# Input terms placed by TensorE limited to the last image, with the matching TensorE, ScalarE and GpSimd schedule changes

A Trainium2 kernel in raw Bass, reviewed for correctness before it was run.

## The reference

~~~python
import numpy as np
import jax
import jax.numpy as jnp
def _softmax(x, axis=-1):
    return jax.nn.softmax(x, axis=axis)
def _gelu(x):
    return jax.nn.gelu(x, approximate=True)
def _silu(x):
    return jax.nn.silu(x)
def _sigmoid(x):
    return jax.nn.sigmoid(x)
def _layernorm(x, axis=-1, eps=1e-05):
    m = jnp.mean(x, axis=axis, keepdims=True)
    v = jnp.var(x, axis=axis, keepdims=True)
    return (x - m) / jnp.sqrt(v + eps)
def _scatter_add(tgt, idx, src, axis=0):
    return tgt.at[idx].add(src)
def _segment_sum(src, seg, n):
    return jax.ops.segment_sum(src, seg, n)
kernel_name = 'mk_vit_tower_postln_d1_tok_img256_r4_55465c'
def setup_inputs(seed: int=0):
    np.random.seed(seed)
    _w = jnp.asarray
    def _rec_inputs():
        import jax
        import jax.numpy as jnp
        _rk = jax.random.key(seed)
        x = 7.22013e-05 + 1.00017 * jax.random.normal(jax.random.fold_in(_rk, 1), (4, 1, 1024, 64), jnp.float32)
        return x
    x = _rec_inputs()
    def _L0_tok_setup():
        import jax, jax.numpy as jnp
        import numpy as np
        T, D_IN, D_INT, D_OUT, B = (1024, 64, 64, 64, 8)
        key = jax.random.key(seed)
        ks = jax.random.split(key, 12)
        s_in = 1.0 / np.sqrt(D_IN)
        s_int = 1.0 / np.sqrt(D_INT)
        return {'x_batched': jax.random.normal(ks[0], (B, 1, T, D_IN), dtype=jnp.float32), 'd_gamma_batched': jax.random.uniform(ks[1], (T, T), dtype=jnp.float32), 'Wq': jax.random.uniform(ks[2], (D_IN, D_INT), jnp.float32, -s_in, s_in), 'bq': jax.random.uniform(ks[3], (D_INT,), jnp.float32, -s_in, s_in), 'Wk': jax.random.uniform(ks[4], (D_IN, D_INT), jnp.float32, -s_in, s_in), 'bk': jax.random.uniform(ks[5], (D_INT,), jnp.float32, -s_in, s_in), 'Wv': jax.random.uniform(ks[6], (D_IN, D_INT), jnp.float32, -s_in, s_in), 'bv': jax.random.uniform(ks[7], (D_INT,), jnp.float32, -s_in, s_in), 'Wo': jax.random.uniform(ks[8], (D_INT, D_OUT), jnp.float32, -s_int, s_int), 'bo': jax.random.uniform(ks[9], (D_OUT,), jnp.float32, -s_int, s_int), 'prelu_a': jnp.float32(0.25)}
    _L0_tok_all = _L0_tok_setup()
    _L0_tok_in = {k: v for k, v in _L0_tok_all.items() if k in ('d_gamma_batched', 'Wq', 'bq', 'Wk', 'bk', 'Wv', 'bv', 'Wo', 'bo', 'prelu_a')}
    del _L0_tok_all
    def _L0_attn_setup():
        import jax, jax.numpy as jnp
        import numpy as np
        B, T, D = (4, 1024, 64)
        EXPAND, D_STATE = (2, 16)
        INNER = D * EXPAND
        key = jax.random.key(seed)
        ks = jax.random.split(key, 8)
        s = 0.02
        return {'x': jax.random.normal(ks[0], (B, T, D), jnp.float32), 'W_in': jax.random.normal(ks[1], (D, 2 * INNER), jnp.float32) * s, 'b_in': jnp.zeros((2 * INNER,), jnp.float32), 'W_conv': jax.random.normal(ks[2], (INNER, INNER), jnp.float32) * s, 'b_conv': jnp.zeros((INNER,), jnp.float32), 'A_log': jax.random.normal(ks[3], (INNER, D_STATE), jnp.float32) * 0.01, 'W_bc': jax.random.normal(ks[4], (INNER, 2 * D_STATE), jnp.float32) * s, 'b_bc': jnp.zeros((2 * D_STATE,), jnp.float32), 'W_dt': jax.random.normal(ks[5], (INNER, INNER), jnp.float32) * s, 'b_dt': jnp.zeros((INNER,), jnp.float32), 'W_out': jax.random.normal(ks[6], (INNER, D), jnp.float32) * s, 'b_out': jnp.zeros((D,), jnp.float32)}
    _L0_attn_all = _L0_attn_setup()
    _L0_attn_in = {k: v for k, v in _L0_attn_all.items() if k in ('W_in', 'b_in', 'W_conv', 'b_conv', 'A_log', 'W_bc', 'b_bc', 'W_dt', 'b_dt', 'W_out', 'b_out')}
    del _L0_attn_all
    def _L0_ffn_setup():
        import jax, jax.numpy as jnp
        import numpy as np
        B, T, IN_DIM = (64, 64, 64)
        HID, OUT_DIM = (128, 64)
        N_LAYERS, N_EXPERTS, N_SHARED = (2, 16, 1)
        key = jax.random.key(seed)
        ks = jax.random.split(key, 10)
        s = 0.02
        x = jax.random.normal(ks[0], (B, T, IN_DIM), dtype=jnp.float32)
        route_id = jax.random.randint(ks[1], (B,), 0, N_EXPERTS)
        Wi = jax.random.normal(ks[2], (HID, IN_DIM), dtype=jnp.float32) * s
        bi = jnp.zeros((HID,), dtype=jnp.float32)
        Wr = jax.random.normal(ks[3], (N_LAYERS, N_EXPERTS, HID, HID), dtype=jnp.float32) * s
        br = jax.random.normal(ks[4], (N_LAYERS, N_EXPERTS, HID), dtype=jnp.float32) * s
        Ws = jax.random.normal(ks[5], (N_LAYERS, N_SHARED, HID, HID), dtype=jnp.float32) * s
        bs = jax.random.normal(ks[6], (N_LAYERS, N_SHARED, HID), dtype=jnp.float32) * s
        Wo = jax.random.normal(ks[7], (OUT_DIM, HID), dtype=jnp.float32) * s
        bo = jnp.zeros((OUT_DIM,), dtype=jnp.float32)
        return {'x': x, 'route_id': route_id, 'Wi': Wi, 'bi': bi, 'Wr': Wr, 'br': br, 'Ws': Ws, 'bs': bs, 'Wo': Wo, 'bo': bo}
    _L0_ffn_all = _L0_ffn_setup()
    _L0_ffn_in = {k: v for k, v in _L0_ffn_all.items() if k in ('route_id', 'Wi', 'bi', 'Wr', 'br', 'Ws', 'bs', 'Wo', 'bo')}
    del _L0_ffn_all
    return {'x': x, 'L0_tok_d_gamma_batched': _L0_tok_in['d_gamma_batched'], 'L0_tok_Wq': _L0_tok_in['Wq'], 'L0_tok_bq': _L0_tok_in['bq'], 'L0_tok_Wk': _L0_tok_in['Wk'], 'L0_tok_bk': _L0_tok_in['bk'], 'L0_tok_Wv': _L0_tok_in['Wv'], 'L0_tok_bv': _L0_tok_in['bv'], 'L0_tok_Wo': _L0_tok_in['Wo'], 'L0_tok_bo': _L0_tok_in['bo'], 'L0_tok_prelu_a': _L0_tok_in['prelu_a'], 'L0_attn_W_in': _L0_attn_in['W_in'], 'L0_attn_b_in': _L0_attn_in['b_in'], 'L0_attn_W_conv': _L0_attn_in['W_conv'], 'L0_attn_b_conv': _L0_attn_in['b_conv'], 'L0_attn_A_log': _L0_attn_in['A_log'], 'L0_attn_W_bc': _L0_attn_in['W_bc'], 'L0_attn_b_bc': _L0_attn_in['b_bc'], 'L0_attn_W_dt': _L0_attn_in['W_dt'], 'L0_attn_b_dt': _L0_attn_in['b_dt'], 'L0_attn_W_out': _L0_attn_in['W_out'], 'L0_attn_b_out': _L0_attn_in['b_out'], 'L0_ffn_route_id': _L0_ffn_in['route_id'], 'L0_ffn_Wi': _L0_ffn_in['Wi'], 'L0_ffn_bi': _L0_ffn_in['bi'], 'L0_ffn_Wr': _L0_ffn_in['Wr'], 'L0_ffn_br': _L0_ffn_in['br'], 'L0_ffn_Ws': _L0_ffn_in['Ws'], 'L0_ffn_bs': _L0_ffn_in['bs'], 'L0_ffn_Wo': _L0_ffn_in['Wo'], 'L0_ffn_bo': _L0_ffn_in['bo']}
def reference(x, L0_tok_d_gamma_batched, L0_tok_Wq, L0_tok_bq, L0_tok_Wk, L0_tok_bk, L0_tok_Wv, L0_tok_bv, L0_tok_Wo, L0_tok_bo, L0_tok_prelu_a, L0_attn_W_in, L0_attn_b_in, L0_attn_W_conv, L0_attn_b_conv, L0_attn_A_log, L0_attn_W_bc, L0_attn_b_bc, L0_attn_W_dt, L0_attn_b_dt, L0_attn_W_out, L0_attn_b_out, L0_ffn_route_id, L0_ffn_Wi, L0_ffn_bi, L0_ffn_Wr, L0_ffn_br, L0_ffn_Ws, L0_ffn_bs, L0_ffn_Wo, L0_ffn_bo):
    import jax
    import jax.numpy as jnp
    def _L0_tok_ref(x_batched, d_gamma_batched, Wq, bq, Wk, bk, Wv, bv, Wo, bo, prelu_a):
        import jax, jax.numpy as jnp
        import numpy as np
        T, D_IN, D_INT, D_OUT, B = (1024, 64, 64, 64, 8)
        x = x_batched.reshape(x_batched.shape[0], T, D_IN)
        q = x @ Wq + bq
        k = x @ Wk + bk
        v = x @ Wv + bv
        scores = jnp.einsum('btd,bsd->bts', q, k)
        retained = jnp.einsum('bts,bsd->btd', d_gamma_batched * scores, v)
        y = retained @ Wo + bo
        out = jnp.where(y >= 0, y, prelu_a * y)
        return out
    def _L0_attn_ref(x, W_in, b_in, W_conv, b_conv, A_log, W_bc, b_bc, W_dt, b_dt, W_out, b_out):
        import jax, jax.numpy as jnp
        import numpy as np
        B, T, D = (4, 1024, 64)
        EXPAND, D_STATE = (2, 16)
        INNER = D * EXPAND
        x_proj = x @ W_in + b_in
        x_main, x_gate = jnp.split(x_proj, 2, axis=-1)
        x_conv = jax.nn.silu(x_main @ W_conv + b_conv)
        A = -jnp.exp(A_log)
        x_bc = x_conv @ W_bc + b_bc
        B_proj, C_proj = jnp.split(x_bc, 2, axis=-1)
        dt = jax.nn.softplus(x_conv @ W_dt + b_dt)
        def scan_step(h, inputs):
            x_t, dt_t, B_t, C_t = inputs
            A_bar = jnp.exp(dt_t[..., None] * A)
            B_bar = dt_t[..., None] * B_t[:, None, :]
            h_new = A_bar * h + B_bar * x_t[..., None]
            y_t = (h_new * C_t[:, None, :]).sum(axis=-1)
            return (h_new, y_t)
        tm = lambda a: jnp.swapaxes(a, 0, 1)
        h0 = jnp.zeros((x.shape[0], INNER, D_STATE), x_conv.dtype)
        _, y_seq = jax.lax.scan(scan_step, h0, (tm(x_conv), tm(dt), tm(B_proj), tm(C_proj)))
        y = jnp.swapaxes(y_seq, 0, 1)
        y = y * jax.nn.silu(x_gate)
        return y @ W_out + b_out
    def _L0_ffn_ref(x, route_id, Wi, bi, Wr, br, Ws, bs, Wo, bo):
        import jax, jax.numpy as jnp
        import numpy as np
        B, T, IN_DIM = (64, 64, 64)
        HID, OUT_DIM = (128, 64)
        N_LAYERS, N_EXPERTS, N_SHARED = (2, 16, 1)
        flat = x.reshape(-1, x.shape[-1])
        n_tok = flat.shape[0]
        route = jnp.repeat(route_id, n_tok // route_id.shape[0])
        h = jax.nn.relu(flat @ Wi.T + bi)
        n_layers, n_experts = (Wr.shape[0], Wr.shape[1])
        for l in range(n_layers):
            shared = (jnp.einsum('nd,shd->snh', h, Ws[l]) + bs[l][:, None, :]).mean(axis=0)
            routed = jnp.zeros_like(h)
            for e in range(n_experts):
                ye = h @ Wr[l, e].T + br[l, e]
                routed = routed + jnp.where((route == e)[:, None], ye, 0.0)
            h = jax.nn.relu(shared + routed + h)
        out = h @ Wo.T + bo
        return out.reshape(*x.shape[:-1], out.shape[-1])
    h = _L0_tok_ref(x, L0_tok_d_gamma_batched, L0_tok_Wq, L0_tok_bq, L0_tok_Wk, L0_tok_bk, L0_tok_Wv, L0_tok_bv, L0_tok_Wo, L0_tok_bo, L0_tok_prelu_a)
    h = _layernorm(h + _L0_attn_ref(h, L0_attn_W_in, L0_attn_b_in, L0_attn_W_conv, L0_attn_b_conv, L0_attn_A_log, L0_attn_W_bc, L0_attn_b_bc, L0_attn_W_dt, L0_attn_b_dt, L0_attn_W_out, L0_attn_b_out), axis=-1)
    h = _layernorm(h + _L0_ffn_ref(h, L0_ffn_route_id, L0_ffn_Wi, L0_ffn_bi, L0_ffn_Wr, L0_ffn_br, L0_ffn_Ws, L0_ffn_bs, L0_ffn_Wo, L0_ffn_bo), axis=-1)
    return h
_drawn_inputs = setup_inputs
def setup_inputs(seed=0):
    import zlib
    import numpy as np
    out = dict(_drawn_inputs(seed))
    spreads = {'L0_attn_b_in': (0.0, 0.8),
     'L0_attn_b_conv': (0.0, 0.8),
     'L0_attn_b_bc': (0.0, 0.8),
     'L0_attn_b_dt': (0.0, 0.8),
     'L0_attn_b_out': (0.0, 2.0),
     'L0_ffn_bi': (0.0, 0.498),
     'L0_ffn_bo': (0.0, 0.1)}
    factors = {'L0_tok_bo': 8.0,
     'L0_attn_W_in': 4.143,
     'L0_attn_W_conv': 5.052,
     'L0_attn_A_log': 27.121,
     'L0_attn_W_bc': 4.727,
     'L0_attn_W_dt': 8.0,
     'L0_attn_W_out': 4.169,
     'L0_ffn_Wi': 2.729,
     'L0_ffn_Wr': 7.148,
     'L0_ffn_br': 8.0,
     'L0_ffn_Ws': 7.238,
     'L0_ffn_bs': 8.0}
    for name, (base, spread) in spreads.items():
        noise = np.random.default_rng([zlib.crc32(name.encode()), seed]).standard_normal(out[name].shape)
        drawn = base * np.exp(spread * noise) if base else spread * noise
        out[name] = jnp.asarray(drawn.astype(out[name].dtype))
    for name, factor in factors.items():
        out[name] = (out[name] * factor).astype(out[name].dtype)
    return out
~~~

## The kernel before

This version failed with a data race:

~~~text
RaceCondition: Single-core race (core 0)
WRITE(ln_x) without proper synchronization with prior op READ(ln_x) which is DVE instruction #38, but this WRITE is only synchronized with DVE instructions through #35.
Prior Instruction I-4155 : DVE TensorCopy wait:S[biases_split]>=2 out=[dt.bfloat16@bias_w_set+8192:[[256, 32], [1, 256]]] in=[dt.float32@ln_x_set+16384:[[512, 32], [1, 256]]]  update:S[biases_split]++1
Current Instruction I-2955 : ACT Activation wait:S[transposed_bc_full]>=1 out=[dt.float32@ln_x_set:[[512, 128], [1, 256]]] in=[dt.float32@tail_set:[[512, 128], [1, 256]], 0, 1, 0] func=ActivationFunctionType.Copy  update:S[transposed_bc_read]++1
~~~

Parts that the change does not touch are left out, as marked.

~~~python
from collections import namedtuple
from contextlib import ExitStack
import concourse.bass as bass
from concourse import mybir
F32 = mybir.dt.float32
BF16 = mybir.dt.bfloat16
I32 = mybir.dt.int32
ALU = mybir.AluOpType
ACT = mybir.ActivationFunctionType
AX = mybir.AxisListType
P = 128
IMAGES = 4
T = 1024
D = 64
INNER = 128
STATES = 16
HID = 128
EXPERTS = 16
LAYERS = 2
HALF = T // 2
TILES = T // P
GROUPS = 64
GROUPS_IMG = GROUPS // IMAGES
GROUP = T // GROUPS_IMG
STEPS = STATES
EPS = 1e-5
SPLIT = (IMAGES - 1,)
Job = namedtuple("Job", "image state first halves at")
JOBS = []
for _b in range(IMAGES):
    for _first in (0, HALF) if _b in SPLIT else (0,):
        for _s in range(STATES):
            _halves = 1 if _b in SPLIT else 2
            JOBS.append(Job(_b, _s, _first, _halves, JOBS[-1].at + JOBS[-1].halves if JOBS else 0))
TOTAL = 2 * STATES * IMAGES
JOB_OF = {job.at + i: q for q, job in enumerate(JOBS) for i in range(job.halves)}
PLACED_STATES = {0: (3, 5, 7), IMAGES - 1: (2, 4, 6, 8, 10, 12, 14)}
PLACED_JOBS = [q for q, job in enumerate(JOBS) if job.state in PLACED_STATES.get(job.image, ())]
VECTOR_JOBS = [q for q, job in enumerate(JOBS) if job.state in ((0, 4, 8, 10, 14) if job.image not in SPLIT else (0, 5, 11))]
KEPT_JOBS = sorted(VECTOR_JOBS + PLACED_JOBS)
GPSIMD_JOBS = [q for q in range(len(JOBS)) if q not in KEPT_JOBS]
LAST_JOB = len(JOBS) - 1
FIRST_WORK_USES, WORK_USES = 12, 22
SIDE_BC, SIDE_Q, SIDE_K0, SIDE_V, SIDE_K1 = range(5)
SIDE_USES = 5
SIDE_AT = {11: SIDE_Q, 12: SIDE_K0, 13: SIDE_V, 14: SIDE_K1}
USE_YT, USE_OUT1, USE_VAR1, USE_F0, USE_L1, USE_L2, USE_OUT2, USE_VAR2, USE_ROWS = 0, 2, 3, 4, 6, 8, 10, 11, 12
TAIL_USES = 13
TAIL_SETUP = 3
EARLY, LATE = 0, 1
RESIDUAL, REST, WHOLE = range(3)
TAIL_FILL = {
    (2, EARLY): ((USE_YT, WHOLE),), (2, LATE): ((USE_YT + 1, WHOLE),), (3, LATE): ((USE_OUT1, RESIDUAL),),
    (4, LATE): ((USE_OUT1, REST),), (5, LATE): ((USE_VAR1, WHOLE),), (6, LATE): ((USE_F0, WHOLE),),
    (7, LATE): ((USE_F0 + 1, WHOLE),), (8, LATE): ((USE_L1, WHOLE),), (9, LATE): ((USE_L1 + 1, WHOLE),),
    (11, LATE): ((USE_L2, WHOLE),), (12, LATE): ((USE_L2 + 1, WHOLE),), (13, LATE): ((USE_OUT2, RESIDUAL),),
    (14, LATE): ((USE_OUT2, REST),), (15, LATE): ((USE_VAR2, WHOLE),), (17, EARLY): ((USE_ROWS, WHOLE),),
}
ACT_TAIL = {4: USE_OUT1, 5: USE_VAR1, 6: USE_F0, 7: USE_F0 + 1, 14: USE_OUT2, 15: USE_VAR2, 17: USE_ROWS}
DVE_TAIL = {2: USE_YT, 3: USE_YT + 1, 6: USE_VAR1, 8: USE_L1, 11: USE_L1 + 1, 12: USE_L2, 13: USE_L2 + 1, 16: USE_VAR2}
TAIL_FROM = {
    USE_OUT1: (USE_YT, USE_YT + 1), USE_L1: (USE_F0,), USE_L1 + 1: (USE_F0 + 1,), USE_L2: (USE_L1,),
    USE_L2 + 1: (USE_L1 + 1,), USE_OUT2: (USE_L2, USE_L2 + 1),
}
ALONE = IMAGES - 1
LAST_STEPS = 19
TAIL_AT = (2, 3, 4, 5, 6, 7, 9, 10, 12, 13, 14, 15, 17, 18, 19, 20, 21, 22, 23)
RELUS = (USE_L1, USE_L1 + 1, USE_L2, USE_L2 + 1)
HALF_PE = {20: "y", 21: "out1", 22: "var1", 24: "f", 25: "layer1", 27: "layer2", 28: "out2", 29: "var2", 31: "rows"}
HALF_ACT = {20: "y", 22: "square1", 23: "log1", 24: "f", 26: "layer1", 28: "layer2", 29: "square2", 30: "log2", 31: "rows"}
HALF_DVE = {21: "y", 23: "var1", 30: "var2"}
FULL_Y, FULL_OUT1, FULL_VAR1, FULL_F, FULL_L1, FULL_L2, FULL_OUT2, FULL_VAR2, FULL_ROWS = 1, 3, 4, 5, 7, 9, 11, 12, 13
F_YG, F_IN, F_L1, F_L2 = 1, 2, 3, 4
WARM_FROM, WARM_TO = 2, 20
BIAS_ROWS = 96
BIAS_STEPS = 6
PACK = [
# ... lines 78 to 83 left out
PACK_AT = {}
PACK_COLS = 0
# ... lines 86 to 88 left out
PACK_FIRST = PACK_AT["ident"][0]
def vit_layer(nc, xT, gammaT, packed, routed_w, route, out):
    with ExitStack() as ctx:
        def sb(name, shape, dt=F32):
            return ctx.enter_context(nc.sbuf_tensor(name, shape, dt))
        def ps(name, shape):
            return ctx.enter_context(nc.psum_tensor(name, shape, F32))
        def sem(name):
            return ctx.enter_context(nc.semaphore(name))
# ... lines 98 to 156 left out
        bc_dram = nc.dram_tensor("bc_dram", (IMAGES, 2 * STATES, T), F32, kind="Internal").ap()
# ... lines 158 to 207 left out
        side_read = sem("side_bank_read")
        s_bias = sem("biases_split")
        gv_done = sem("mixed_used")
        prelu_part = sem("prelu_parts")
# ... lines 212 to 231 left out
        PHASES = range(-1, IMAGES + 2)
        def parts(p, n):
            k = STEPS * p + n
            if 0 <= p < IMAGES and p in SPLIT:
                return [(2 * k, 2 * k + 1), (2 * k + 1, 2 * k + 2)]
            return [(2 * k, 2 * k + 2)]
# ... lines 238 to 246 left out
        def step_of(p, n):
            head = p + 1 if p + 1 < IMAGES else None
            following = p + 2 if p + 2 < IMAGES else None
            return head, following, STEPS * p + n
        def scanned(k):
            return 0 <= k < STEPS * IMAGES
        def end_of(q):
            return JOBS[q].at + JOBS[q].halves
        def begun(low, high):
            return [q for q, job in enumerate(JOBS) if low <= job.at < high]
        def ended(low, high):
            return [q for q in range(len(JOBS)) if low < end_of(q) <= high]
        def own_limit(at):
            if at + 2 < 0:
                return 0
            return end_of(JOB_OF[at + 2]) if at + 2 < TOTAL else TOTAL
        def on_vector(q):
            return q in VECTOR_JOBS
        def vector_made(q):
            return sum(JOBS[s].halves for s in VECTOR_JOBS if s < q)
        def gpsimd_made(q):
            return sum(JOBS[s].halves for s in GPSIMD_JOBS if s < q)
        def kept_made(q):
            return sum(JOBS[s].halves for s in KEPT_JOBS if s < q)
        def placed_made(q):
            return sum(JOBS[s].halves for s in PLACED_JOBS if s < q)
        def placed_left(q):
            earlier = [s for s in PLACED_JOBS if s < q and (JOBS[q].halves == 2 or JOBS[s].halves == 2
                                                            or placed_made(s) % 2 == placed_made(q) % 2)]
            return placed_made(earlier[-1]) + JOBS[earlier[-1]].halves if earlier else 0
        def order_of_placed(b):
            return sorted(PLACED_STATES).index(b)
        def job_with(made, jobs, piece):
            return [q for q in jobs if made(q) <= piece < made(q) + JOBS[q].halves][0]
        def halved(q):
            return JOBS[q].halves == 2 and JOBS[q].state >= TILES - 1
        def ub_made(q):
            return (ub_own, vector_made(q) + JOBS[q].halves) if on_vector(q) else (ub_ready, gpsimd_made(q) + JOBS[q].halves)
        def b_loads(k):
            return 16 * sum(s % 3 == k % 3 and any(q not in PLACED_JOBS for q in begun(2 * s, 2 * s + 2)) for s in range(k + 1))
        def ring(at, halves):
            return slice(at % 6 * HALF, (at % 6 + halves) * HALF)
# ... lines 289 to 324 left out
        def _(sp):
# ... lines 326 to 332 left out
            def rows(k, row0):
                b, n = k // STEPS, k % STEPS
                if b not in SPLIT:
                    return bc_dram[b, row0 + n, :].partition_broadcast(P)
                first, s = HALF * (n // TILES), 2 * (n % TILES)
# ... lines 338 to 345 left out
            def load_b(k):
# ... lines 347 to 349 left out
                if k >= 3:
                    for q in begun(2 * (k - 3), 2 * (k - 2)):
                        if q not in PLACED_JOBS:
                            sp.wait_ge(*ub_made(q))
                wanted = [q for q in begun(2 * k, 2 * k + 2) if q not in PLACED_JOBS]
                if b in SPLIT and len(wanted) == 1:
                    job = JOBS[wanted[0]]
# ... lines 357 to 373 left out
            for p in PHASES:
                for n in range(STEPS):
                    head, following, k = step_of(p, n)
                    if head is not None and n == 11:
                        sp.wait_ge(side_read, side_use(head, SIDE_BC) + 1)
                        for i in range(4):
# ... lines 380 to 383 left out
                    if scanned(k + 2):
                        load_c(k + 2)
                    if n == STEPS - 1 and p + 3 < IMAGES:
                        if head == 0:
                            sp.wait_ge(next_full, 4)
# ... lines 389 to 419 left out
        def _(pe):
# ... lines 421 to 528 left out
            def states_out(q):
# ... lines 530 to 532 left out
                else:
                    pe.wait_ge(hc_ready, end_of(q))
                if job.state == 0 and job.image:
                    pe.wait_ge(y_read, job.image)
                for c in range(job.halves * TILES // 2):
                    at, to = job.at % 6 * HALF + c * P, job.first + c * P
# ... lines 539 to 552 left out
            def transpose_u(b):
# ... lines 554 to 556 left out
                for i in range(2):
# ... lines 558 to 568 left out
                    mm.then_inc(u_t_full, 1)
            def place_terms(q):
                job = JOBS[q]
                pe.wait_ge(term_ready, placed_made(q) + job.halves)
                pe.wait_ge(scan_done, job.at + job.halves - 2)
                rows_sb = placed_rows[job.image][placed_made(q) % 2]
                for c in range(job.halves * TILES // 2):
                    at = two_banks(job.at, job.halves).start + c * P
# ... lines 577 to 586 left out
            def last_part(b, n, half_step):
                for use, part in TAIL_FILL.get((n, half_step), ()):
# ... lines 589 to 614 left out
                    elif use in (USE_L1, USE_L1 + 1, USE_L2, USE_L2 + 1):
                        layer, i = (use - USE_L1) // 2, (use - USE_L1) % 2
                        if b == 0 and use == USE_L1:
                            pe.wait_ge(s_bias, BIAS_STEPS)
                            pe.wait_ge(s_rt, 3)
                        if layer == 0:
# ... lines 621 to 707 left out
                if part == "rows":
                    pe.wait_ge(half_out[g], 2)
                    for c in range(TILES // 4):
                        mm = nc.tensor.transpose(bank_a[:, c * P:(c + 1) * P], half_y[g][:, c * P:(c + 1) * P], ident)
                    mm.then_inc(full, 1)
            def centred_weights():
                pe.wait_ge(tail_read, 2)
                pe.wait_ge(s_pack2, 16)
                centre64 = const("centre", D)[:, 0:D]
                nc.tensor.matmul(tail[:, 128:192], const("w_out_t", D), centre64, start=True, stop=True)
                nc.tensor.matmul(tail[:, 192:256], const("w_o_t", D), centre64, start=True, stop=True)
                nc.tensor.matmul(tail[:, 256:257], const("centre"), const("b_out"), start=True, stop=True)
                mm = nc.tensor.matmul(tail[:, 257:258], const("centre"), const("b_o"), start=True, stop=True)
                mm.then_inc(tail_full, 1)
            first_projections()
            scores(0, 0)
            first_values()
            folded_weights()
            for p in range(-1, IMAGES):
                for n in range(STEPS):
                    head, following, k = step_of(p, n)
                    for b, m in last_steps(p, n, 0):
                        last_part(b, m, EARLY)
                    if head is not None and n + 1 < TILES:
                        scores(head, n + 1)
                    if head is not None and n < TILES:
                        retention(head, n)
                    for i, (start, end) in enumerate(parts(p, n)):
                        if i:
                            for b, m in last_steps(p, n, i):
                                last_part(b, m, EARLY)
                        if p == ALONE and WARM_FROM <= 2 * n + i < WARM_TO:
                            if 2 * n + i == WARM_FROM:
                                pe.wait_ge(u_t_read, 2 * order_of_placed(ALONE) + 2)
                            keep_warm(work[:, HALF:T], 1)
                        if p == ALONE and 2 * n + i >= 24:
                            if 2 * n + i == 24:
                                pe.wait_ge(tail_read, TAIL_SETUP + TAIL_USES * ALONE)
                            keep_warm(tail, 1)
                        if p == ALONE:
                            for q in begun(start + 1, end + 1):
                                if q in PLACED_JOBS:
                                    place_terms(q)
                        for q in ended(start - 4, end - 4):
                            states_out(q)
                        if p == 0:
                            for q in begun(start + 2, end + 2):
                                if q in PLACED_JOBS:
                                    place_terms(q)
                        if p == ALONE:
                            for b, m in last_steps(p, n, i):
                                last_part(b, m, LATE)
                            if 2 * n + i in HALF_PE:
                                if HALF_PE[2 * n + i] == "y":
                                    half_residual(0, half_banks(0)[2])
                                half_tail(0, HALF_PE[2 * n + i])
                    if head is not None and n == 9:
                        conv_product(head)
                    if head is not None and n == 10:
                        from_xc(head)
                    if head == ALONE and n == 11:
                        transpose_bc(ALONE)
                    if head == ALONE and n == 14:
                        transpose_u(ALONE)
                    if head == 0 and n == 10:
                        transpose_bc(0)
                    if head == 0 and n == 13:
                        transpose_u(0)
                    if head == 0 and n == 11:
                        next_projections()
                    if following is not None and head > 0 and n in SIDE_AT:
                        side_projection(head, SIDE_AT[n])
                    if following is not None and n == STEPS - 1:
                        scores(following, 0)
                    if p != ALONE:
                        for b, m in last_steps(p, n, 0):
                            last_part(b, m, LATE)
                    if head is not None and n == 9:
                        gate_product(head)
                    if p == -1 and n == 8:
                        centred_weights()
                        keep_warm(slot, 2)
            def end_of_program():
                half_residual(1, half_banks(1)[2])
                for q in ended(TOTAL - 4, TOTAL - 2):
                    states_out(q)
                pe.wait_ge(scan_done, TOTAL)
                keep_warm(slot, 1)
                for q in ended(TOTAL - 2, TOTAL):
                    states_out(q)
                keep_warm(slot, 1)
                half_tail(1, "y")
                keep_warm(slot, 1)
                half_tail(1, "out1")
                keep_warm(slot, 1)
                half_tail(1, "var1")
                keep_warm(slot, 3)
                half_tail(1, "f")
                keep_warm(slot, 1)
                half_tail(1, "layer1")
                half_tail(1, "layer2")
                keep_warm(slot, 1)
                half_tail(1, "out2")
                keep_warm(slot, 1)
                half_tail(1, "var2")
                keep_warm(slot, 3)
                half_tail(1, "rows")
            end_of_program()
        @block.scalar
        def _(act):
            act.dma_start(pack[:, 0:PACK_FIRST], packed[:, 0:PACK_FIRST]).then_inc(s_pack, 16)
            act.dma_start(pack[:, PACK_FIRST:], packed[:, PACK_FIRST:]).then_inc(s_pack2, 16)
            act.preload_act_table_set("natural_log_exp_and_others")
            act.dma_start(route_i[:, :], route.partition_broadcast(BIAS_ROWS)).then_inc(s_route, 16)
            act.wait_ge(s_pack, 16)
            nc.scalar.activation(neg_a[:, :], const("a_log"), ACT.Exp).then_inc(s_ea, 1)
            at = PACK_AT["bo_tok"][0]
            nc.scalar.activation(neg_ba[:, :], pack[:, at:at + 2], ACT.Copy, scale=-1.0).then_inc(s_neg, 1)
            def decay_exp(q, target, columns):
                job = JOBS[q]
                if job.state == 0 and job.first == 0:
                    act.wait_ge(delta_ready, 2 * job.image + 2)
                    if job.image == 0:
                        act.wait_ge(s_na, 1)
                op = nc.scalar.activation(target, delta[:, job.image % 2, columns], ACT.Exp,
                                          scale=neg_a[:, job.state:job.state + 1])
                op.then_inc(decay_ready, (columns.stop - columns.start) // HALF)
            def own_decay(q):
                made, halves = kept_made(q), JOBS[q].halves
                if made >= 2:
                    act.wait_ge(scan_done, end_of(job_with(kept_made, KEPT_JOBS, made + halves - 3)))
                decay_exp(q, decay_own[:, two_banks(made, halves)], tokens(q))
            def fill_slot(q):
                job = JOBS[q]
                if on_vector(q) and job.state == 0 and job.first == 0:
                    act.wait_ge(u_ready, job.image + 1)
                if q == 0:
                    act.wait_ge(next_read, 3)
                in_halves = job.halves == 2 and q > 0 and halved(q - 1)
                for at, halves in ((job.at, 1), (job.at + 1, 1)) if in_halves else ((job.at, job.halves),):
                    if at + halves > 2:
                        act.wait_ge(scan_done, at + halves - 2)
                    first = job.first + (at - job.at) * HALF
                    columns = slice(first, first + halves * HALF)
                    if on_vector(q):
                        nc.scalar.activation(slot[:, two_banks(at, halves)], u[:, job.image % 2, columns], ACT.Copy)\
                            .then_inc(u_copied, halves)
                    else:
                        decay_exp(q, slot[:, two_banks(at, halves)], columns)
            def read_bc_t(b):
                act.wait_ge(bc_t_full, order_of_placed(b) + 1)
                source = acc_r if b == ALONE else tail
                nc.scalar.activation(bc_t[b][:, 0:2 * P], source[:, 0:2 * P], ACT.Copy).then_inc(bc_t_read, 1)
            def read_u_t(b):
                before = 2 * order_of_placed(b)
                for i in range(2):
                    columns = slice(i * HALF, (i + 1) * HALF)
                    act.wait_ge(u_t_full, before + i + 1)
                    source = work[:, columns] if b == ALONE else tail[:, :]
                    nc.scalar.activation(u_t[b][:, columns], source, ACT.Copy).then_inc(u_t_read, 1)
            def scale_terms(q):
                job, made = JOBS[q], placed_made(q)
                if job.image == ALONE and made == placed_made(PLACED_JOBS[0]) or q == PLACED_JOBS[0] or \
                        JOBS[PLACED_JOBS[PLACED_JOBS.index(q) - 1]].image != job.image:
                    act.wait_ge(u_t_read, 2 * order_of_placed(job.image) + 2)
                    act.wait_ge(bc_t_read, order_of_placed(job.image) + 1)
                if placed_left(q):
                    act.wait_ge(term_placed, placed_left(q))
                rows_sb = placed_rows[job.image][made % 2]
                for c in range(job.halves * TILES // 2):
                    token = job.first // P + c
                    at = token % 2 * P + 2 * STATES * (token // 2) + job.state
                    op = nc.scalar.activation(rows_sb[:, c * P:(c + 1) * P], u_t[job.image][:, token * P:(token + 1) * P],
                                              ACT.Identity, scale=bc_t[job.image][:, at:at + 1])
                op.then_inc(term_ready, job.halves)
            def first_evictions():
                act.wait_ge(first_full, 1)
                nc.scalar.activation(q2[:, :], acc_r[:, :], ACT.Copy).then_inc(first_read, 1)
                act.wait_ge(first_full, 2)
                nc.scalar.activation(kT[:, 0:HALF], work[:, 0:HALF], ACT.Copy).then_inc(first_read, 1)
                act.wait_ge(first_full, 4)
                nc.scalar.activation(v_sb[:, :, :], acc_r[:, :].rearrange("p (c d) -> p c d", d=D), ACT.Copy)\
                    .then_inc(first_read, 1)
            def side_eviction(b, use):
                act.wait_ge(side_full, side_use(b, use) + 1)
                if use == SIDE_BC:
                    nc.scalar.activation(bc, acc_r[:, 0:T // 4], ACT.Identity, bias=const("b_bc")).then_inc(side_read, 1)
                elif use == SIDE_Q:
                    nc.scalar.activation(q2[:, :], acc_r[:, :], ACT.Copy).then_inc(side_read, 1)
                elif use == SIDE_V:
                    nc.scalar.activation(v_sb[:, :, :], acc_r[:, :].rearrange("p (c d) -> p c d", d=D), ACT.Copy)\
# ... lines 899 to 974 left out
            def half_tail(g, part):
# ... lines 976 to 1002 left out
                if part == "f":
                    for i, bank in enumerate((bank_a, bank_b)):
                        if g == 0 or i == 0:
                            act.wait_ge(full, FULL_F + i)
                            nc.scalar.activation(half_f[g][:, chunk(i)], bank[:, chunk(0)], ACT.Relu, bias=const("b_i"))\
                                .then_inc(half_f_ready[g][i], 1)
                if part in ("layer1", "layer2"):
                    second = part == "layer2"
                    for i, bank in enumerate((bank_a, bank_b)):
                        if g == 0 or i == 1:
                            act.wait_ge(full, (FULL_L2 if second else FULL_L1) + i)
                            nc.scalar.activation(half_f[g][:, chunk(i)], bank[:, chunk(second)], ACT.Relu)\
# ... lines 1015 to 1018 left out
            first_evictions()
            for p in PHASES:
                for n in range(STEPS):
                    head, following, k = step_of(p, n)
                    if head is not None and n == 9:
                        convolution(head)
                    for i, (start, end) in enumerate(parts(p, n)):
                        for q in begun(start + 2, end + 2):
                            if q not in PLACED_JOBS:
                                fill_slot(q)
                        if i == 0 and head is not None:
                            if n == 7:
                                prelu_parts(head)
                            if n == 9:
                                gates(head)
                                if head == 0:
                                    side_eviction(head, SIDE_BC)
                                act.preload_act_table_set("natural_log_exp_and_others")
                            if n == 10:
                                if head > 0:
                                    side_eviction(head, SIDE_BC)
                                softplus_parts(head)
                            if n == 11:
                                softplus_curve(head)
                        if i == 0 and following is not None and head > 0 and n in SIDE_AT:
                            side_eviction(head, SIDE_AT[n])
                        for b, m in last_steps(p, n, i):
                            last_part(b, m)
                        if p == ALONE and 2 * n + i in HALF_ACT:
                            half_tail(0, HALF_ACT[2 * n + i])
                        for q in range(len(JOBS)):
                            if own_limit(start) <= JOBS[q].at < own_limit(end) and q in KEPT_JOBS:
                                own_decay(q)
                                if q in PLACED_JOBS:
                                    scale_terms(q)
                    if head == ALONE and n == 12:
                        read_bc_t(ALONE)
                    if head == ALONE and n == 15:
                        read_u_t(ALONE)
                    if head == 0 and n == 11:
                        read_bc_t(0)
                    if p == 0 and n == 0:
                        read_u_t(0)
                    if head is not None and n == 8:
                        act.preload_act_table_set("silu_and_others")
            def end_of_program():
                half_tail(1, "y")
                half_tail(1, "square1")
                half_tail(1, "log1")
                half_tail(1, "f")
                half_tail(1, "layer1")
                half_tail(1, "layer2")
                half_tail(1, "square2")
                half_tail(1, "log2")
                half_tail(1, "rows")
            end_of_program()
        @block.gpsimd
        def _(pool):
            def combine_weights():
                pool.wait_ge(s_pack2, 16)
                for layer in range(LAYERS):
                    at = PACK_AT["w_s"][0] + layer * HID
                    nc.gpsimd.tensor_tensor(expert_w[:, layer, EXPERTS, :], pack[:, at:at + HID], ident, ALU.add)\
                        .then_inc(s_ws, 1)
                pool.wait_ge(s_ws, 2)
                pool.wait_ge(s_rw, 16)
                for layer in range(LAYERS):
                    w = expert_w[:, layer, 0:EXPERTS, :]
                    nc.gpsimd.tensor_tensor(w, w, expert_w[:, layer, EXPERTS, :].unsqueeze(1)
                                            .broadcast_to([P, EXPERTS, HID]), ALU.add).then_inc(s_cw, 1)
                pool.wait_ge(s_cw, 2)
                pool.sem_inc(s_cw, 1)
            def drive(q):
                job, made = JOBS[q], gpsimd_made(q)
                k = job.at // 2
                if job.state == 1 and job.first == 0:
                    pool.wait_ge(u_ready, job.image + 1)
                pool.wait_ge(b_loaded[k % 3], b_loads(k))
                if made + job.halves > 6:
                    pool.wait_ge(scan_done, end_of(job_with(gpsimd_made, GPSIMD_JOBS, made + job.halves - 7)))
                nc.gpsimd.tensor_tensor(ub[:, ring(made, job.halves)], u[:, job.image % 2, tokens(q)],
                                        b_row[:, ring(job.at, job.halves)], ALU.mult).then_inc(ub_ready, job.halves)
            def weigh(q):
                job = JOBS[q]
                k, here = job.at // 2, ring(job.at, job.halves)
                pool.wait_ge(scan_done, end_of(q))
                pool.wait_ge(c_loaded[k % 3], 16 * (k // 3 + 1))
                if end_of(q) > 6:
                    pool.wait_ge(hc_used, end_of(q) - 6)
                nc.gpsimd.tensor_tensor(hc[:, here], h[:, here], c_row[:, here], ALU.mult).then_inc(hc_ready, job.halves)
            combine_weights()
            for p in PHASES:
                for n in range(STEPS):
                    for start, end in parts(p, n):
                        for q in ended(start - 2, end - 2):
                            if q != LAST_JOB:
                                weigh(q)
                        for q in begun(start + 2, end + 2):
                            if not on_vector(q):
                                drive(q)
        @block.vector
        def _(dve):
            nc.vector.memset(kT[:, 0:2 * INNER], 0.0).then_inc(s_mc0, 1)
            nc.vector.memset(x_in[D:P, :], 0.0).then_inc(s_ones, 1)
            dve.wait_ge(s_ones, 1)
            nc.vector.memset(x_in[D:D + 1, :], 1.0).then_inc(s_ones, 1)
            dve.wait_ge(tail_full, 1)
            nc.vector.tensor_copy(wvo[:, :], tail[:, 0:D]).then_inc(s_wvo, 1)
            dve.wait_ge(s_wvo, 1)
            dve.sem_inc(tail_read, 1)
            dve.wait_ge(s_ea, 1)
            nc.vector.tensor_scalar(neg_a[:, :], neg_a[:, :], -1.0, None, ALU.mult).then_inc(s_na, 1)
            dve.wait_ge(first_full, 3)
            nc.vector.tensor_copy(kT[:, HALF:T], work[:, HALF:T]).then_inc(first_read2, 1)
            def folded_weights():
                dve.wait_ge(tail_full, 2)
                dve.wait_ge(s_pack, 16)
                nc.vector.tensor_copy(w_mc[:, :], tail[:, 192:192 + INNER]).then_inc(s_wvo, 1)
                nc.vector.tensor_tensor(b_mc[:, :], tail[:, 320:321], const("b_conv"), ALU.add).then_inc(s_wvo, 1)
                dve.wait_ge(s_wvo, 3)
                dve.sem_inc(tail_read, 1)
            def next_evictions(uses):
                for use in uses:
                    dve.wait_ge(next_full, use + 1)
                    if use == 0:
                        nc.vector.tensor_copy(q2[:, :], acc_r[:, :]).then_inc(next_read, 1)
                    elif use == 3:
                        nc.vector.tensor_copy(v_sb[:, :, :], acc_r[:, :].rearrange("p (c d) -> p c d", d=D))\
                            .then_inc(next_read, 1)
                    else:
                        at = slice((use - 1) * HALF, use * HALF)
                        nc.vector.tensor_copy(kT[:, at], slot[:, at]).then_inc(next_read, 1)
            def routes():
                dve.wait_ge(s_route, 16)
                dve.wait_ge(s_pack2, 16)
                nc.vector.tensor_copy(route_f[:, :], route_i[:, :]).then_inc(s_rt, 1)
                dve.wait_ge(s_rt, 1)
                nc.vector.tensor_scalar(route_eq[:, :], route_f[:, :], const("expert", BIAS_ROWS), None, ALU.is_equal)\
# ... lines 1157 to 1171 left out
            def split_biases():
                biases = const("biases", BIAS_ROWS)
                rest = ln_x[0:BIAS_ROWS, 0:LAYERS * HID]
                nc.vector.tensor_copy(bias_w[:, :], biases).then_inc(s_bias, 1)
                dve.wait_ge(s_bias, 1)
                nc.vector.tensor_tensor(rest, biases, bias_w[:, :], ALU.subtract).then_inc(s_bias, 1)
                dve.wait_ge(s_bias, 2)
                nc.vector.tensor_copy(bias_w[32:64, :], rest[32:64, :]).then_inc(s_bias, 1)
                nc.vector.tensor_copy(bias_w[64:96, :], rest[64:96, :]).then_inc(s_bias, 1)
                dve.wait_ge(s_bias, 4)
                nc.vector.tensor_tensor(rest[64:96, :], rest[64:96, :], bias_w[64:96, :], ALU.subtract).then_inc(s_bias, 1)
                dve.wait_ge(s_bias, 5)
                nc.vector.tensor_copy(bias_w[64:96, :], rest[64:96, :]).then_inc(s_bias, 1)
            def centred_weights():
                dve.wait_ge(tail_full, 3)
# ... lines 1187 to 1195 left out
            def scan_job(q):
                job = JOBS[q]
                for at, halves in ((job.at, 1), (job.at + 1, 1)) if halved(q) else ((job.at, job.halves),):
                    done = at + halves - job.at
                    here = two_banks(at, halves)
                    if q in KEPT_JOBS:
                        if on_vector(q):
                            drive(q, here, ring(at, halves), vector_made(q) + done)
                        else:
# ... lines 1205 to 1311 left out
            for p in PHASES:
                for n in range(STEPS):
                    head, following, k = step_of(p, n)
                    if k == 0:
                        scan_job(0)
                    if head is not None and n < TILES:
                        weight_scores(head, n)
                    if p == -1 and n == 1:
                        folded_weights()
                    for i, (start, end) in enumerate(parts(p, n)):
                        for q in ended(start, end):
                            if q:
                                scan_job(q)
                        if p == ALONE:
                            for b, m in last_steps(p, n, i):
                                last_part(b, m)
                            if 2 * n + i in HALF_DVE:
                                half_tail(0, HALF_DVE[2 * n + i])
                    if head is not None and n == 8:
                        prelu(head)
                    if head == 0 and n == 11:
                        next_evictions((0, 1, 2))
                    if head is not None and n == 12:
                        step_sizes(head)
                    if head is not None and n == 13:
                        inputs(head)
                        if head == 0:
# ... lines 1339 to 1355 left out
def kernel(**inputs):
# ... lines 1357 to 1410 left out
    arrays = {
        "xT": np.ascontiguousarray(a["x"].reshape(IMAGES, T, D).transpose(0, 2, 1)),
        "gammaT": np.ascontiguousarray(tok["d_gamma_batched"].T),
        "packed": packed,
# ... lines 1415 to 1418 left out
    args = [nc.dram_tensor(name, v.shape, mybir.dt.from_np(v.dtype), kind="ExternalInput").ap()
            for name, v in arrays.items()]
    out = nc.dram_tensor("out", (IMAGES, T, D), F32, kind="ExternalOutput").ap()
# ... lines 1422 to 1425 left out
~~~

## The change

The scan's input terms u·B for some states are built by ScalarE and placed into PSUM by TensorE, which takes work off GpSimd. This version uses that path only for the last image. Image 0 goes back to the GpSimd path, so its transposes and the copies that shared memory with `ln_x` are gone. GpSimd now drives exactly the jobs in `GPSIMD_JOBS`, and TensorE places terms from one merged loop.

~~~diff
--- before.py
+++ after.py
@@ -33,9 +33,9 @@
             _halves = 1 if _b in SPLIT else 2
             JOBS.append(Job(_b, _s, _first, _halves, JOBS[-1].at + JOBS[-1].halves if JOBS else 0))
 TOTAL = 2 * STATES * IMAGES
 JOB_OF = {job.at + i: q for q, job in enumerate(JOBS) for i in range(job.halves)}
-PLACED_STATES = {0: (3, 5, 7), IMAGES - 1: (2, 4, 6, 8, 10, 12, 14)}
+PLACED_STATES = {IMAGES - 1: (2, 4, 6, 8, 10, 12, 14)}
 PLACED_JOBS = [q for q, job in enumerate(JOBS) if job.state in PLACED_STATES.get(job.image, ())]
 VECTOR_JOBS = [q for q, job in enumerate(JOBS) if job.state in ((0, 4, 8, 10, 14) if job.image not in SPLIT else (0, 5, 11))]
 KEPT_JOBS = sorted(VECTOR_JOBS + PLACED_JOBS)
 GPSIMD_JOBS = [q for q in range(len(JOBS)) if q not in KEPT_JOBS]
@@ -743,18 +743,13 @@
                         if p == ALONE and 2 * n + i >= 24:
                             if 2 * n + i == 24:
                                 pe.wait_ge(tail_read, TAIL_SETUP + TAIL_USES * ALONE)
                             keep_warm(tail, 1)
-                        if p == ALONE:
-                            for q in begun(start + 1, end + 1):
-                                if q in PLACED_JOBS:
-                                    place_terms(q)
+                        for q in begun(start + 1, end + 1) if p == ALONE else begun(start + 2, end + 2):
+                            if q in PLACED_JOBS and (p == ALONE or JOBS[q].image == 0):
+                                place_terms(q)
                         for q in ended(start - 4, end - 4):
                             states_out(q)
-                        if p == 0:
-                            for q in begun(start + 2, end + 2):
-                                if q in PLACED_JOBS:
-                                    place_terms(q)
                         if p == ALONE:
                             for b, m in last_steps(p, n, i):
                                 last_part(b, m, LATE)
                             if 2 * n + i in HALF_PE:
@@ -768,12 +763,8 @@
                     if head == ALONE and n == 11:
                         transpose_bc(ALONE)
                     if head == ALONE and n == 14:
                         transpose_u(ALONE)
-                    if head == 0 and n == 10:
-                        transpose_bc(0)
-                    if head == 0 and n == 13:
-                        transpose_u(0)
                     if head == 0 and n == 11:
                         next_projections()
                     if following is not None and head > 0 and n in SIDE_AT:
                         side_projection(head, SIDE_AT[n])
@@ -855,8 +846,10 @@
                     else:
                         decay_exp(q, slot[:, two_banks(at, halves)], columns)
             def read_bc_t(b):
                 act.wait_ge(bc_t_full, order_of_placed(b) + 1)
+                if b == 0:
+                    act.wait_ge(s_bias, BIAS_STEPS)
                 source = acc_r if b == ALONE else tail
                 nc.scalar.activation(bc_t[b][:, 0:2 * P], source[:, 0:2 * P], ACT.Copy).then_inc(bc_t_read, 1)
             def read_u_t(b):
                 before = 2 * order_of_placed(b)
@@ -1054,12 +1047,8 @@
                     if head == ALONE and n == 12:
                         read_bc_t(ALONE)
                     if head == ALONE and n == 15:
                         read_u_t(ALONE)
-                    if head == 0 and n == 11:
-                        read_bc_t(0)
-                    if p == 0 and n == 0:
-                        read_u_t(0)
                     if head is not None and n == 8:
                         act.preload_act_table_set("silu_and_others")
             def end_of_program():
                 half_tail(1, "y")
@@ -1113,9 +1102,9 @@
                         for q in ended(start - 2, end - 2):
                             if q != LAST_JOB:
                                 weigh(q)
                         for q in begun(start + 2, end + 2):
-                            if not on_vector(q):
+                            if q in GPSIMD_JOBS:
                                 drive(q)
         @block.vector
         def _(dve):
             nc.vector.memset(kT[:, 0:2 * INNER], 0.0).then_inc(s_mc0, 1)
~~~

## The check

The check is the build for the chip, then a run in the instruction-level simulator with its race detector on. The run must end, and the outputs must be finite and agree with the reference within bounds. The ways it can end:

A. it passes
B. a data race: two accesses to the same memory (SBUF, PSUM or DRAM) that nothing orders, a PSUM bank conflict among them
C. a semaphore race: a wait that different increments can meet, or an increment or clear that is not ordered with a wait and can change what the wait sees
D. deadlock or hang: instructions wait on each other for ever, whether the build finds the cycle, the simulator stops, or the run times out
E. NaN or inf turns up in an output or on the way
F. wrong values: finite, but they differ from the reference by more than the check allows
G. a read of memory that was never written or still holds another tile's data, or an access out of bounds
H. the build refuses the kernel: no space, an operand or instruction that the hardware rules do not allow, or a check of the builder such as low-precision accumulation
I. the chip stops the program with an error

## The review, before the run

**The reported race.** The ACT write into `ln_x` was a `[128, 256]` copy from `tail`, which matches `read_bc_t(0)`. That call, `read_u_t(0)` and both image 0 transposes are removed. The added wait `act.wait_ge(s_bias, BIAS_STEPS)` sits under `if b == 0` and is now never reached. This race is closed.

**GpSimd counts.** The old test `if not on_vector(q)` also drove placed jobs. That added `ub_ready` increments which `gpsimd_made` does not count. With `if q in GPSIMD_JOBS`, increments match `ub_made` and the ring index. In the last image GpSimd has states 1, 3, 7, 9, 13 and 15, vector has 0, 5 and 11, and placed has 2, 4, …, 14. That makes 16 states. Image 0 now has the same division as images 1 and 2. Safe.

**B rows.** Every pair of the last image still has a job that is not placed, so `b_loads` counts each load. Safe as far as the code is shown.

**Placed indices.** `order_of_placed(ALONE)` is now 0. `bc_t_full` is awaited at 1, `u_t_full` at 1 and 2, and `u_t_read` at 2. The visible calls never pass image 0, which would raise an error. A call in a hidden line is a small risk.

**TensorE order.** For `p == ALONE`, `place_terms` still precedes `states_out`. At part (96+j, 97+j) it places the job at 97+j and waits for `scan_done` ≥ 96+j. The `states_out` of the part before needs only older scans. There is no cycle there, provided that `term_ready` arrives.

**ScalarE order, the doubtful place.** Images 0 to 2 take 48 jobs of two halves, so the last image starts at half 96. Its job at 98 is state 2, which is placed.

Take phase p = 2, n = 15, where head is 3 = `ALONE` and k = 47. `parts` gives one pair, (94, 96).
- `own_limit(94)` is `end_of(JOB_OF[96])` = 97.
- `own_limit(96)` is `end_of(JOB_OF[98])` = 99.

The loop therefore takes the jobs at 97 and 98. The job at 97 is state 1, which is not kept. The job at 98 is kept and placed, so ScalarE runs `own_decay(q)` and then `scale_terms(q)` here.

`own_decay` can proceed. Its `kept_made` is 31, so it waits for piece 29, the image 2 job at 92, which means `scan_done` ≥ 94. VectorE reaches that without help.

`scale_terms` then has made = 0 and `q == PLACED_JOBS[0]`. It executes `act.wait_ge(u_t_read, 2 * order_of_placed(job.image) + 2)`, a wait for 2. The only visible increments of `u_t_read` are the two in `read_u_t`, on ScalarE itself. That call is `if head == ALONE and n == 15: read_u_t(ALONE)`. It stands after the parts loop of this same step, so it is later in the same stream.

The PSUM page of the Trainium skill says that ScalarE's queue is strict FIFO, so nothing behind the wait can satisfy it. `u_t_read` is 0 here, because the removed image 0 calls were its only earlier source. Keeping image 0 would not have helped: the wait would be for 4 with 2 delivered.

ScalarE stops there. `term_ready` stays at 0 and TensorE blocks in `place_terms` for the job at 98. VectorE can scan 96 and 97 but not 98, and GpSimd and the loads follow. If the first placed state were 3 (half 99), its terms would fall in p = 3, after `read_u_t`. State 2 is one step too early.

**Before that point.** `read_bc_t(ALONE)` at n = 12 reads `acc_r`, and `transpose_u` at n = 14 writes `work`. Their waits and the storage behind `bc_t[ALONE]` are partly hidden. A race there could be reported first.

**Numerics and space.** The placed path computes the same product with a per-partition scale. Nothing visible is allocated anew.

The least trusted place is the ScalarE order at p = 2, n = 15.

A 4%, B 6%, C 1%, D 85%, E 0.5%, F 1%, G 1%, H 1%, I 0.5%

Forecast: D

## The result

The version deadlocked.

~~~text
DeadlockException: Deadlock detected!
simulate(): machine quiescent with 5 timeline(s) still parked — deadlock:
  core 0 I-1137: parked on SemWait { wait: SyncWait { sync_type: semaphore, id: 180, ant_name: Some("half_ub_by_vector_ready"), wait_mode: sem_ge_imm, wait_value: Some(32), wait_reg: None }, receive_overhead_ns: 0 }
  core 0 I-2370: parked on SemWait { wait: SyncWait { sync_type: semaphore, id: 134, ant_name: Some("halves_of_scaled_terms_ready"), wait_mode: sem_ge_imm, wait_value: Some(1), wait_reg: None }, receive_overhead_ns: 12 }
  core 0 I-3258: parked on SemWait { wait: SyncWait { sync_type: semaphore, id: 133, ant_name: Some("transposed_u_read"), wait_mode: sem_ge_imm, wait_value: Some(2), wait_reg: None }, receive_overhead_ns: 4 }
  core 0 I-3806: parked on SemWait { wait: SyncWait { sync_type: semaphore, id: 181, ant_name: Some("half_scans_done"), wait_mode: sem_ge_imm, wait_value: Some(99), wait_reg: None }, receive_overhead_ns: 8 }
  core 0 I-4673: parked on SemWait { wait: SyncWait { sync_type: semaphore, id: 135, ant_name: Some("halves_of_scaled_terms_in_psum"), wait_mode: sem_ge_imm, wait_value: Some(1), wait_reg: None }, receive_overhead_ns: 11 }
  Core 0: ACT waits for an instruction of its own.
  Core 0: ACT is stuck at I-3258 (EventSemaphore, just before kernel.py:873): transposed_u_read (Sem133) is 0 and must be >= 2. ACT I-3264 (Activation, kernel.py:860) would add 1, but comes 5 instructions after this wait, on the same engine; 1 more instruction would add to it.
  Core 0: PE is stuck at I-2370 (EventSemaphore, just before kernel.py:577): halves_of_scaled_terms_ready (Sem134) is 0 and must be >= 1. ACT I-3262 (Activation, kernel.py:873) would add 1, but comes 4 instructions after I-3258, where ACT is stuck; 13 more instructions would add to it.
  Core 0: PL is stuck at I-3806 (EventSemaphore, just before kernel.py:1097): half_scans_done (Sem181) is 98 and must be >= 99. DVE I-4674 (TensorScalarPtr, kernel.py:1209) would add 1, but comes 1 instruction after I-4673, where DVE is stuck; 29 more instructions would add to it.
  Core 0: SP is stuck at I-1137 (DMACopy, kernel.py:357): half_ub_by_vector_ready (Sem180) is 31 and must be >= 32. DVE I-4694 (TensorTensor, kernel.py:1183) would add 1, but comes 12 instructions after I-4673, where DVE is stuck; 4 more instructions would add to it.
[cut]
~~~

## The repair

A later version passed the same check. Against the failing version:

~~~diff
--- before.py
+++ after.py
@@ -1009,18 +1009,20 @@
                 if part == "rows":
                     act.wait_ge(full, FULL_ROWS)
                     nc.scalar.activation(half_res[g], bank_a[:, chunk(0)], ACT.Copy).then_inc(half_rows[g], 1)
             first_evictions()
             for p in PHASES:
                 for n in range(STEPS):
                     head, following, k = step_of(p, n)
                     if head is not None and n == 9:
                         convolution(head)
+                    if head == ALONE and n == 15:
+                        read_u_t(ALONE)
                     for i, (start, end) in enumerate(parts(p, n)):
                         for q in begun(start + 2, end + 2):
                             if q not in PLACED_JOBS:
                                 fill_slot(q)
                         if i == 0 and head is not None:
                             if n == 7:
                                 prelu_parts(head)
                             if n == 9:
                                 gates(head)
@@ -1040,20 +1042,18 @@
                         if p == ALONE and 2 * n + i in HALF_ACT:
                             half_tail(0, HALF_ACT[2 * n + i])
                         for q in range(len(JOBS)):
                             if own_limit(start) <= JOBS[q].at < own_limit(end) and q in KEPT_JOBS:
                                 own_decay(q)
                                 if q in PLACED_JOBS:
                                     scale_terms(q)
                     if head == ALONE and n == 12:
                         read_bc_t(ALONE)
-                    if head == ALONE and n == 15:
-                        read_u_t(ALONE)
                     if head is not None and n == 8:
                         act.preload_act_table_set("silu_and_others")
             def end_of_program():
                 half_tail(1, "y")
                 half_tail(1, "square1")
                 half_tail(1, "log1")
                 half_tail(1, "f")
                 half_tail(1, "layer1")
                 half_tail(1, "layer2")
~~~

## Which parts matter

Each of these was run through the same check:

- only the part of the repair at lines 1018 to 1018 (from `for i, (start, end) in enumerate(parts(p, n)):`) of the failing version: failed with a data race ("RaceCondition: Single-core race (core 0) / WRITE(kT) without proper synchronization with prior op READ(kT) which is Activation instruction #188, but this WRITE is only synchronized with Activation instructions through #185. / Prior Instruction I-3263 : ACT Activation wait:S[transposed_bc_read]>=1 out=[dt.float32@q2_set:[[512, 128], [1, 128]]] in=[dt.float32@kT_set:[[1024, 128], [1, 128]], 0, dt.float32@x_in_set+2:[[1024, 128], [1, 1]], 0] func=ActivationFunctionType.Identity ")
- only the part of the repair at lines 1049 to 1050 (from `if head == ALONE and n == 15:`) of the failing version: deadlocked, as before

## Why

**The fault.** ScalarE waits on a semaphore that only later instructions of its own stream would raise. Two places in its loop cause this.

The holder is `scale_terms(q)`, called inside the parts loop. For the first placed job it executes `act.wait_ge(u_t_read, 2 * order_of_placed(job.image) + 2)`. With `PLACED_STATES` reduced to the last image, `order_of_placed` is 0, so the wait is for 2.

The supplier is `if head == ALONE and n == 15:` / `read_u_t(ALONE)`. It stands after the parts loop, in the body of the same step.

**The arithmetic.** The last image starts at half 96, so its state 2 is the job at 98. At p = 2, n = 15, head is 3 and `parts` gives (94, 96). `own_limit(94)` is 97 and `own_limit(96)` is 99, so the kept jobs from 97 up to 98 are handled there. That includes the job at 98, and `scale_terms` runs before `read_u_t` in code order. ScalarE waits at I-3258 with `transposed_u_read` at 0. The tool places I-3264, the instruction that would add 1, later on the same engine.

**The other four engines follow.**
- PE waits for `halves_of_scaled_terms_ready` ≥ 1. ScalarE's I-3262, behind the wait, would supply it.
- DVE waits for `halves_of_scaled_terms_in_psum` ≥ 1. By its name this comes from the placing that PE has not reached; the increment is in a hidden line.
- GpSimd's `weigh` for the job at 98 needs `half_scans_done` ≥ 99. It stands at 98, so halves 96 and 97 were scanned.
- SP needs 32 in `half_ub_by_vector_ready`, which is 31. Images 0 to 2 give 30, state 0 of the last image gives 31, and state 5 would give 32.

**Relation to the change.** The change did not create this order. The earlier version has the same two calls in the same order and would have waited for 4 with 2 delivered from image 0. That run ended at its race, so this wait was not seen in a run.

**The repair.** It moves the call ahead of the parts loop of the same step. The two increments then precede the wait. They depend on `transpose_u(ALONE)`, which PE issues at n = 14, one step earlier. This cures the cycle; no wait is weakened.

The runs of parts agree:
- Removing the late call alone deadlocked as before. From the shown code, `u_t_read` then has no visible source.
- Adding the early call alone got past that wait and hit a race on `kT`. The earlier access is an ACT read of `kT` that waits on `transposed_bc_read` and reads its scale at `x_in_set+2`. That fits the first tile of the state 2 job in `scale_terms`. In code order `read_u_t(ALONE)` then comes a second time and writes the transposed u again, with no visible wait for that read. The writing instruction is not printed, so naming the second call as the writer is an inference.

Both lines are therefore needed: the early call removes the deadlock, and the deletion keeps the buffer from being written twice.

## On a chip

A chip would hang as well. The PSUM page of the Trainium skill describes ScalarE's queue as strict FIFO, so the increments behind the wait could never run, and the hang-debugging page lists unsatisfiable semaphore waits among the causes of kernel hangs. It was not run on a chip.

## The review in hindsight

The review was right, and its mechanism is the one the tool printed. The deciding step was to evaluate `own_limit` at p = 2, n = 15 and find the job at 98 inside 97 to 99. It then compared the place of `scale_terms` with that of `read_u_t` in the same step. It also predicted `u_t_read` at 0, PE blocked in `place_terms`, and the scans stopping after 97. The tool reports 98 scans done, which is the same point.

Its remark that the image 0 calls would not have helped holds in the code: 4 wanted, 2 delivered. It left 4% for a pass and 6% for a race ahead of this point, because parts of the waits were not visible; neither came. There is no real flaw to name.

## What to carry to other kernels

When an engine waits on a semaphore that it alone raises, list the raises and the waits in that engine's issue order, and check that enough raises stand before each wait, the first one above all. A look-ahead loop can reach a job one step before the step to which it seems to belong. When a report is fixed by removing part of a schedule, trace the remaining path again, because an earlier failure can hide an unsatisfiable wait further on. When moving a call that fills a buffer, remove the old one too: with both in place, the run above failed with a race.
